# A change to a kernel

A Trainium2 kernel in Tile for eight cores. Each change is traced through the code before it is run; then its result is given, and at the end why.

## The inputs

From the reference program:

~~~python
kernel_name = 'mk_decoder_postln_d1_seqx_r4_31ab53'
~~~

The reference program's inputs, by name, type and shape, before any split over the cores:

~~~text
x: bfloat16 [4, 512, 512]
ctx_2048: bfloat16 [4, 512, 512]
L0_attn_ln_g: bfloat16 [512]
L0_attn_ln_b: bfloat16 [512]
L0_attn_Wq: bfloat16 [512, 512]
L0_attn_bq: bfloat16 [512]
L0_attn_Wk: bfloat16 [512, 512]
L0_attn_bk: bfloat16 [512]
L0_attn_Wv: bfloat16 [512, 512]
L0_attn_bv: bfloat16 [512]
L0_attn_Wo: bfloat16 [512, 512]
L0_attn_bo: bfloat16 [512]
L0_ffn_router_weight: bfloat16 [512, 64]
L0_ffn_gate_proj: bfloat16 [64, 512, 192]
L0_ffn_up_proj: bfloat16 [64, 512, 192]
L0_ffn_down_proj: bfloat16 [64, 192, 512]
~~~

## The kernel

This version passes the check below. Parts that the changes do not touch are left out, as marked.

~~~python
import numpy as np
import concourse.bass as bass
import concourse.tile as tile
from concourse import mybir
BF = mybir.dt.bfloat16
F16 = mybir.dt.float16
F32 = mybir.dt.float32
I32 = mybir.dt.int32
U32 = mybir.dt.uint32
ALU = mybir.AluOpType
AF = mybir.ActivationFunctionType
AX = mybir.AxisListType.X
GROUPS = [list(range(8))]
NEG = -1.0e9
SCALE = 1.0 / float(np.sqrt(32.0))
def input_shard_spec():
    b = ("core_a", "core_b")
    e = ("core_a", "core_b", "hbm")
    return {
        "x": (b, None, None),
        "ctx_2048": (b, None, None),
        "L0_ffn_gate_proj": (e, None, None),
        "L0_ffn_up_proj": (e, None, None),
        "L0_ffn_down_proj": (e, None, None),
    }
def _consts():
# ... lines 27 to 32 left out
    iotas = np.tile(np.repeat(np.arange(16.0), 8), 16)[None, :].repeat(128, 0)
# ... lines 34 to 44 left out
    trash = np.tile(2049.0 + p[:, None] + 128.0 * np.arange(2)[None, :], (1, 8))
    return cb.astype(np.float32), ch.astype(np.float32), trash.astype(np.float32)
def kernel(tc, ins, outs):
    nc = tc.nc
# ... lines 49 to 54 left out
    for c in range(8):
        aux[c, 1, :, 0:128] = NEG if c % 2 == 0 else 0.0
        aux[c, 2, :, 128:256] = 0.0 if c % 2 == 0 else NEG
    import ml_dtypes
    cb_d = nc.inline_tensor(cb_np, name="cst_b")
# ... lines 60 to 63 left out
    with contextlib.ExitStack() as es:
        W = es.enter_context(tc.sbuf_pool(name="w", bufs=1))
        wk = es.enter_context(tc.sbuf_pool(name="wk", bufs=2))
        es_at = contextlib.ExitStack()
        AT = es_at.enter_context(tc.sbuf_pool(name="at", bufs=1))
        ps = es.enter_context(tc.psum_pool(name="ps", bufs=1))
        def pa(name, shape=(128, 512), dt=F32):
            return ps.tile(list(shape), dt, tag="a", bufs=3, name=name)
        def pb(name):
            return ps.tile([128, 1024], F32, tag="b", bufs=2, name=name)
        om = ps.tile([128, 512], F32, tag="o", bufs=1, name="om")
        EV = mybir.EngineType
        es_m = contextlib.ExitStack()
# ... lines 77 to 79 left out
        wu = W.tile([128, 512], BF, name="wu")
        nc.vector.memset(wu[:], 0.0)
        half = W.tile([128, 4], F32, name="half")
# ... lines 83 to 87 left out
        xk = AT.tile([128, 4, 512], BF, name="xk")
        for i in range(4):
            xd = nc.sync.dma_start(out=xk[:, i, :], in_=ins["x"][0, bass.ds(blk[i], 128), :])
        id32 = W.tile([128, 128], F32, name="id32")
        nc.scalar.dma_start(out=id32[:], in_=cb_d[:, 0:128])
        gb = W.tile([128, 2, 4], BF, name="gb")
        nc.scalar.dma_start(out=gb[:, 0, :], in_=ins["L0_attn_ln_g"][:].rearrange("(p k) -> p k", k=4))
        nc.scalar.dma_start(out=gb[:, 1, :], in_=ins["L0_attn_ln_b"][:].rearrange("(p k) -> p k", k=4))
        def wload(name, eng, pat="(p k) n -> p k n"):
            t = AT.tile([128, 4, 512], BF, tag=name, name=name)
            kw = {"k": 4} if "(p k)" in pat else {"m": 4}
            eng.dma_start(out=t[:], in_=ins[name][:, :].rearrange(pat, **kw))
            return t
        st1 = AT.tile([128, 16, 768], BF, name="st1")
        st2 = AT.tile([128, 16, 768], BF, name="st2")
# ... lines 103 to 105 left out
        cb = W.tile([128, 512], BF, name="cb")
# ... lines 107 to 111 left out
        brow = AT.tile([12, 128], BF, name="brow")
        for i, n in enumerate(("bq", "bk", "bv")):
            nc.sync.dma_start(out=brow[4 * i:4 * i + 4, :], in_=ins["L0_attn_" + n][:].rearrange("(m p) -> m p", m=4))
        ctx = AT.tile([128, 4, 512], BF, name="ctx")
# ... lines 116 to 118 left out
        gbf = W.tile([128, 2, 4], F32, name="gbf")
        vh = AT.tile([128, 4, 16, 33], BF, name="vh")
        vl = AT.tile([128, 4, 16, 33], BF, name="vl")
        v2 = AT.tile([128, 4, 16, 33], BF, name="v2")
        pg = nc.dram_tensor("pg", [2304, 512], BF)
        xg = nc.dram_tensor("xg", [2048, 512], BF)
        def warm(n):
            for _ in range(n):
                nc.tensor.matmul(om[:, 392:512], wu[:, 0:128], wu[:, 0:120], start=True, stop=True)
        def ln_rs(mv):
            rs = wk.tile([128, 1], F32, tag="rs", bufs=8, name="rs")
            nc.gpsimd.tensor_scalar_add(rs[:], mv[:, 1:2], 1e-5)
            nc.gpsimd.tensor_tensor(rs[:], rs[:], half[:, 0:1], ALU.pow)
            return rs
        def ln_stats(y):
            st = wk.tile([128, 6], F32, tag="st", bufs=4, name="st")
            nc.vector.bn_stats(st[:], y)
            mv = wk.tile([128, 2], F32, tag="mv", bufs=8, name="mv")
            nc.vector.bn_aggr(mv[:], st[:])
            return mv, ln_rs(mv)
        def ln_apply(dst, y, mv, rs):
            nc.vector.tensor_scalar(dst, y, mv[:, 0:1], rs[:, 0:1], ALU.subtract, ALU.mult)
        warm(70)
        xn = AT.tile([128, 4, 512], F32, tag="A", name="xn")
        mv4 = wk.tile([128, 4, 2], F32, bufs=1, name="mv4")
        rs4 = wk.tile([128, 4], F32, bufs=1, name="rs4")
        nb4 = wk.tile([128, 4], F32, bufs=1, name="nb4")
        def stats4(i):
            st = wk.tile([128, 6], F32, tag="st", bufs=4, name="st")
            nc.vector.bn_stats(st[:], xk[:, i, :])
            nc.vector.bn_aggr(mv4[:, i, :], st[:])
        def rs_nb(i, n):
            r = rs4[:, i:i + n]
            nc.gpsimd.tensor_scalar_add(r, mv4[:, i:i + n, 1], 1e-5)
            nc.gpsimd.tensor_tensor(r, r, half[:, 0:n], ALU.pow)
        def nb_xn(i, n):
            nc.vector.scalar_tensor_tensor(nb4[:, i:i + n], mv4[:, i:i + n, 0], -1.0, rs4[:, i:i + n], ALU.mult, ALU.mult)
            for j in range(i, i + n):
                nc.scalar.activation(out=xn[:, j, :], in_=xk[:, j, :], func=AF.Identity, scale=rs4[:, j:j + 1], bias=nb4[:, j:j + 1])
# ... lines 158 to 168 left out
        xh = AT.tile([128, 4, 512], BF, tag="B", name="xh")
        xl = AT.tile([128, 4, 512], BF, tag="C", name="xl")
        for k in range(4):
# ... lines 172 to 176 left out
            if k:
                warm(2)
            nc.scalar.activation(out=xh[:, k, :], in_=tp[:], func=AF.Identity, scale=gbf[:, 0, k:k + 1])
            nc.vector.scalar_tensor_tensor(xl[:, k, :], tp[:], gbf[:, 0, k:k + 1], xh[:, k, :], ALU.mult, ALU.subtract)
        bps = pa("bps", [128, 12], BF)
        nc.tensor.transpose(bps[:], brow[:], ident[0:12, 0:12])
        bcol = W.tile([128, 12], F32, name="bcol")
        nc.vector.tensor_copy(bcol[:], bps[:])
        cbp = om[:, 0:12]
        def bias(i, w_):
            for m in range(4):
                for k in range(4):
                    nc.tensor.matmul(cbp[:, 4 * i + m:4 * i + m + 1], w_[:, k, 128 * m:128 * (m + 1)], gb[:, 1, k:k + 1], start=(k == 0), stop=(k == 3))
        bias(0, wq)
        bias(1, wkk)
        nc.vector.tensor_tensor(bcol[:, 0:8], bcol[:, 0:8], cbp[:, 0:8], ALU.add)
        wo = wload("L0_attn_Wo", nc.scalar, "(m p) n -> p m n")
        borow = AT.tile([1, 512], BF, name="borow")
        nc.scalar.dma_start(out=borow[:], in_=ins["L0_attn_bo"][:].rearrange("(o n) -> o n", o=1))
        wr = W.tile([128, 4, 64], BF, name="wr")
# ... lines 197 to 203 left out
        dn = [AT.tile([128, 4, 768], BF, tag=f"D{i}", name=f"dn{i}") for i in range(3)]
        def own(t, k):
            return t[:, k, :].rearrange("p (a o t) -> p a o t", a=2, o=2)[:, :, 0, :]
        st1v = st1[:].rearrange("p (m r) t -> p m r t", r=4)
        for mp in range(2):
            ms = slice(2 * mp, 2 * mp + 2)
            for m in (2 * mp, 2 * mp + 1):
                kp = pb("kp")
                cols = slice(128 * m, 128 * (m + 1))
                for k in range(4):
                    nc.tensor.matmul(kp[:, 0:512], wkk[:, k, cols], xh[:, k, :], start=(k == 0), stop=False)
                    nc.tensor.matmul(kp[:, 0:512], wkk[:, k, cols], xl[:, k, :], start=False, stop=(k == 3))
                for k in range(4):
                    qo = kp[:, 512:768].rearrange("p (a t) -> p a t", a=2)
                    nc.tensor.matmul(qo, wq[:, k, cols], own(xh, k), start=(k == 0), stop=False)
                    nc.tensor.matmul(qo, wq[:, k, cols], own(xl, k), start=False, stop=(k == 3))
                nc.scalar.activation(out=dn[0][:, m, 256:768], in_=kp[:, 0:512], func=AF.Identity, bias=bcol[:, 4 + m:5 + m])
                nc.vector.scalar_tensor_tensor(dn[1][:, m, 256:768], kp[:, 0:512], bcol[:, 4 + m:5 + m], dn[0][:, m, 256:768], ALU.add, ALU.subtract)
                nc.gpsimd.tensor_copy(dn[2][:, m, 256:768], dn[0][:, m, 256:768])
                nc.scalar.activation(out=dn[0][:, m, 0:256], in_=kp[:, 512:768], func=AF.Identity, bias=bcol[:, m:m + 1])
                nc.vector.scalar_tensor_tensor(dn[2][:, m, 0:256], kp[:, 512:768], bcol[:, m:m + 1], dn[0][:, m, 0:256], ALU.add, ALU.subtract)
                nc.gpsimd.tensor_copy(dn[1][:, m, 0:256], dn[0][:, m, 0:256])
            for b3 in range(3):
                for r in range(4):
                    eng = (nc.scalar if mp == 0 else nc.sync, nc.gpsimd, nc.sync)[b3]
                    eng.dma_start(out=st1v[32 * b3:32 * b3 + 32, ms, r, :], in_=dn[b3][32 * r:32 * r + 32, ms, :])
        cT = AT.tile([128, 4, 512], BF, tag="A", name="cT")
        st2v = st2[:].rearrange("p (m r) t -> p m r t", r=4)
        def ctxt(m):
            tp = pa("tpc", [128, 512], BF)
            for i in range(4):
                nc.tensor.transpose(tp[:, 128 * i:128 * (i + 1)], ctx[:, i, 128 * m:128 * (m + 1)], ident)
            nc.scalar.copy(cT[:, m, :], tp[:])
            if m == 3:
                for r in range(4):
                    for row in (0, 32):
                        nc.gpsimd.dma_start(out=st2v[row:row + 32, :, r, 256:768], in_=cT[32 * r:32 * r + 32, :, :])
        vps = {}
        def vproj(i, half_):
            if half_ == 0:
                vps[i] = pa("vp")
            vp = vps[i]
            for k in (0, 1) if half_ == 0 else (2, 3):
                nc.tensor.matmul(vp[:], xh[:, k, 128 * i:128 * (i + 1)], wv[:, k, :], start=(k == 0), stop=False)
                nc.tensor.matmul(vp[:], xl[:, k, 128 * i:128 * (i + 1)], wv[:, k, :], start=False, stop=(k == 3))
            if half_ == 1:
                vp3 = vp[:].rearrange("p (h d) -> p h d", h=16)
                nc.scalar.copy(vh[:, i, :, 0:32], vp3)
                nc.vector.tensor_tensor(vl[:, i, :, 0:32], vp3, vh[:, i, :, 0:32], ALU.subtract)
        def vbias():
            bias(2, wv)
            nc.vector.tensor_tensor(bcol[:, 8:12], bcol[:, 8:12], cbp[:, 8:12], ALU.add)
            for m in range(4):
                nc.vector.tensor_copy(bvr[:, 0, m, :], bcol[:, 8 + m:9 + m].to_broadcast([128, 128]))
                nc.vector.tensor_scalar(bvr[:, 1, m, :], bvr[:, 0, m, :], -1.0, bcol[:, 8 + m:9 + m], ALU.mult, ALU.add)
        nc.gpsimd.memset(v2[:, :, :, 32:33], 1.0)
        for i in range(4):
            nc.gpsimd.tensor_copy(v2[:, i, :, 0:32], ctx[:, i, :].rearrange("p (h d) -> p h d", h=16))
        gw = W.tile([128, 8, 4, 192], BF, name="gw")
        uw = W.tile([128, 8, 4, 192], BF, name="uw")
        d0 = W.tile([128, 8, 512], BF, name="d0")
        d1 = W.tile([128, 8, 512], BF, name="d1")
        gu1 = W.tile([128, 8, 4, 128], BF, name="gu1")
        ch = W.tile([128, 2336], F16, name="ch")
        trash = W.tile([128, 16], F32, name="trash")
        nc.gpsimd.dma_start(out=ch[:], in_=ch_d[:, :])
        nc.gpsimd.dma_start(out=trash[:], in_=tr_d[:, :])
        bvr = AT.tile([128, 2, 4, 128], BF, name="bvr")
        def g_load(q):
            e2 = slice(2 * q, 2 * q + 2)
            nc.sync.dma_start(out=gw[:, e2], in_=ins["L0_ffn_gate_proj"][e2, :, :].rearrange("e (p k) n -> p e k n", k=4))
            nc.gpsimd.tensor_copy(gu1[:, e2, :, 0:64], gw[:, e2, :, 128:192])
        def u_load(q):
            e2 = slice(2 * q, 2 * q + 2)
            nc.sync.dma_start(out=uw[:, e2], in_=ins["L0_ffn_up_proj"][e2, :, :].rearrange("e (p k) n -> p e k n", k=4))
            nc.gpsimd.tensor_copy(gu1[:, e2, :, 64:128], uw[:, e2, :, 128:192])
        def d_load(q):
            e4 = slice(4 * q, 4 * q + 4)
            nc.sync.dma_start(out=d0[:, e4], in_=ins["L0_ffn_down_proj"][e4, 0:128, :].rearrange("e p n -> p e n"))
            nc.sync.dma_start(out=d1[0:64, e4], in_=ins["L0_ffn_down_proj"][e4, 128:192, :].rearrange("e p n -> p e n"))
        def z_load(a, n):
            nc.sync.dma_start(out=pg[128 * a:128 * (a + n), :].rearrange("(a p) d -> p a d", p=128), in_=wu[:].unsqueeze(1).to_broadcast([128, n, 512]))
# ... lines 286 to 295 left out
        class Attention:
            def __init__(self, sx, r0, vs, post):
                self.sx, self.r0, self.vs, self.post = sx, r0, vs, post
                self.nm, self.P = {}, {}
            def q(self, hd, a):
                return self.sx[:, hd, 128 * a:128 * a + 128]
            def k(self, hd, lo, hi):
                return self.sx[:, hd, 256 + lo:256 + hi]
            def p1(self, a, u):
                g, c = u // 4, u % 4
                if c == 0:
                    self.nm[a, g] = wk.tile([128, 8 if a == 0 else 4], BF, tag=f"nm{a}", bufs=3, name="nm")
                xa = pa("s1")
                if a == 0:
                    for j in range(2):
                        hd = 2 * u + j
                        nc.tensor.matmul(xa[:, 256 * j:256 * j + 256], self.q(hd, 0), self.k(hd, 0, 256), start=True, stop=True)
                        nc.tensor.matmul(xa[:, 256 * j:256 * j + 128], ident, tri, start=False, stop=True, skip_group_check=True)
                    nc.vector.reduce_max(self.nm[a, g][:, 2 * c:2 * c + 2], xa[:].rearrange("p (j k) -> p j k", j=2), axis=AX, negate=True)
                else:
                    nc.tensor.matmul(xa[:], self.q(u, 1), self.k(u, 0, 512), start=True, stop=True)
                    nc.tensor.matmul(xa[:, 256:384], ident, tri, start=False, stop=True, skip_group_check=True)
                    nc.vector.reduce_max(self.nm[a, g][:, c:c + 1], xa[:], axis=AX, negate=True)
            def row(self, a, g):
                n = 8 if a == 0 else 4
                mt = om[0:n, 264:392]
                nc.tensor.matmul(mt, self.nm[a, g][:], ident, start=True, stop=True)
                mts = wk.tile([8, 128], BF, tag="mts", bufs=3, name="mts")
                nc.vector.tensor_copy(mts[0:n, :], mt)
                rd = nc.sync.dma_start(out=self.sx[self.r0:self.r0 + 1, n * g:n * g + n, 128 * a:128 * a + 128], in_=mts[0:n, :])
                with tc.issue_after(rd.ins):
                    paced.pop(0)()
            def s2(self, a, u):
                tt = pb("s2")
                nk = 2 if a == 0 else 4
                for j in range(8 // nk):
                    hd = 8 // nk * u + j
                    for kb in range(nk):
                        c0 = 128 * (nk * j + kb)
                        nc.tensor.matmul(tt[:, c0:c0 + 128], self.k(hd, 128 * kb, 128 * kb + 128), self.q(hd, a), start=True, stop=True)
                        if kb == 2 * a:
                            nc.tensor.matmul(tt[:, c0:c0 + 128], tri, ident, start=False, stop=True, skip_group_check=True)
                t = AT.tile([128, 1024], F16, tag="pT", bufs=5, name="pT")
                nc.scalar.activation(out=t[:], in_=tt[:], func=AF.Exp, scale=SCALE)
                self.P[a, u] = t
            def av(self, a, g):
                n, nk = (8, 2) if a == 0 else (4, 4)
                o0 = 0 if a == 0 else 132 * (g % 2)
                o = om[:, o0:o0 + 33 * n].rearrange("p (i d) -> p i d", i=n)
                for i in range(n):
                    src = self.P[a, 2 * g + 2 * i // n]
                    i2 = i % (n // 2)
                    c, tot = 0, nk * len(self.vs)
                    for kb in range(nk):
                        c0 = 128 * (nk * i2 + kb)
                        for v_ in self.vs:
                            nc.tensor.matmul(o[:, i, :], src[:, c0:c0 + 128], v_[:, kb, n * g + i, :], start=(c == 0), stop=(c == tot - 1))
                            c += 1
                rc = wk.tile([128, 8, 1], F32, tag="rc", bufs=2, name="rc")
                nc.vector.reciprocal(rc[:, 0:n], o[:, :, 32:33])
                aof = wk.tile([128, 256], F32, tag="aof", bufs=2, name="aof")
                nc.vector.tensor_tensor(aof[:, 0:32 * n].rearrange("p (i d) -> p i d", i=n), o[:, :, 0:32], rc[:, 0:n].to_broadcast([128, n, 32]), ALU.mult)
                self.post(a, g, aof[:, 0:32 * n])
        aoT = AT.tile([128, 4, 2, 2, 128], BF, tag="B", name="aoT")
        hls = {}
        def post1(a, g, aof):
            w_ = 256 if a == 0 else 128
            hl = wk.tile([128, 2, 256], BF, tag="hl", bufs=4, name="hl")
            nc.scalar.copy(hl[:, 0, 0:w_], aof)
            nc.vector.tensor_tensor(hl[:, 1, 0:w_], aof, hl[:, 0, 0:w_], ALU.subtract)
            for m in range(w_ // 128):
                hls[a, w_ // 128 * g + m] = hl[:, :, 128 * m:128 * m + 128]
        xr = AT.tile([128, 2, 512], F32, tag="L0_attn_Wk", name="xr")
        xrp = AT.tile([128, 2, 2, 512], BF, tag="L0_attn_Wq", name="xrp")
        def resid():
            cps = pa("cps")
            for m in range(4):
                for f in range(2):
                    nc.tensor.matmul(cps[:], bvr[:, f, m, :], wo[:, m, :], start=(m == 0 and f == 0), stop=False)
            nc.tensor.matmul(cps[:], cb[0:1, 384:512], borow[:], start=False, stop=True)
            for a in range(2):
                nc.vector.tensor_tensor(xr[:, a, :], cps[:], xk[:, 2 * a, :], ALU.add)
                nc.gpsimd.tensor_copy(xrp[:, a, 0, :], xr[:, a, :])
                nc.gpsimd.tensor_tensor(xrp[:, a, 1, :], xr[:, a, :], xrp[:, a, 0, :], ALU.subtract)
        yps = {}
        def aot(a, ms):
            tp = pa("tpo", [128, 4, 2, 128], BF)
            for i, m in enumerate(ms):
                for f in range(2):
                    nc.tensor.transpose(tp[:, i, f, :], hls[a, m][:, f, :], ident)
            nc.scalar.copy(aoT[:, ms[0]:ms[-1] + 1, a], tp[:, 0:len(ms)])
        def wom(a, ms):
            if 0 in ms:
                yps[a] = pa("yp")
                for f in range(2):
                    nc.tensor.matmul(yps[a][:], ident, xrp[:, a, f, :], start=(f == 0), stop=False)
            for m in ms:
                for f in range(2):
                    nc.tensor.matmul(yps[a][:], aoT[:, m, a, f, :], wo[:, m, :], start=False, stop=(m == 3 and f == 1))
        x1 = AT.tile([128, 2, 512], F32, tag="A", name="x1")
        x1hls = AT.tile([128, 2, 16, 64], BF, tag="D0", name="x1hls")
        def ln1(a):
            yp = yps[a]
            mv, rs = ln_stats(yp[:])
            nb = wk.tile([128, 1], F32, tag="nb", bufs=4, name="nb")
            nc.vector.scalar_tensor_tensor(nb[:], mv[:, 0:1], -1.0, rs[:], ALU.mult, ALU.mult)
            v = lambda t: t.rearrange("p (h d) -> p h d", h=16)
            nc.scalar.activation(out=x1hls[:, a, :, 0:32], in_=v(yp[:]), func=AF.Identity, scale=rs[:, 0:1], bias=nb[:, 0:1])
            ln_apply(x1[:, a, :], yp[:], mv, rs)
            nc.vector.tensor_tensor(x1hls[:, a, :, 32:64], v(x1[:, a, :]), x1hls[:, a, :, 0:32], ALU.subtract)
        def x1t(a):
            for g in range(2):
                tq = pa("tpq", [64, 8, 128], BF)
                for i in range(8):
                    nc.tensor.transpose(tq[:, i, :], x1hls[:, a, 8 * g + i, :], ident)
                (nc.scalar.copy if g == 0 else nc.vector.tensor_copy)(st2[0:64, 8 * g:8 * g + 8, 128 * a:128 * a + 128], tq[:])
        y2 = AT.tile([128, 2, 512], F32, tag="L0_attn_Wv", name="y2")
        ysts = wk.tile([128, 2, 4, 6], F32, bufs=1, name="ysts")
        def post2(a, g, aof):
            w_ = 256 if a == 0 else 128
            cols = slice(w_ * g, w_ * g + w_)
            (nc.vector if a == 1 and g == 3 else nc.gpsimd).tensor_tensor(y2[:, a, cols], aof, x1[:, a, cols], ALU.add)
            nc.vector.bn_stats(ysts[:, a, g, :], y2[:, a, cols])
        x2f = W.tile([128, 2, 512], F32, name="x2f")
        x2 = W.tile([128, 2, 512], BF, name="x2")
        x2T = AT.tile([128, 4, 256], F32, tag="C", name="x2T")
        wr32 = W.tile([128, 4, 64], F32, name="wr32")
        nc.gpsimd.tensor_copy(wr32[:], wr[:])
        wt = W.tile([128, 8, 2, 8], BF, name="wt")
        m8 = W.tile([128, 2, 8], F32, name="m8")
        nm = W.tile([128, 2], F32, name="nmr")
        sm = W.tile([128, 2], F32, name="sm")
        ex = W.tile([128, 2, 64], F32, name="ex")
        em = W.tile([128, 2, 64], F32, name="em")
        def ln2(a):
            mv = wk.tile([128, 2], F32, tag="mv", bufs=8, name="mv")
            nc.vector.bn_aggr(mv[:], ysts[:, a, 0:2 + 2 * a, :].rearrange("p m s -> p (m s)"))
            rs = ln_rs(mv)
            ln_apply(x2f[:, a, :], y2[:, a, :], mv, rs)
        def x2t(a):
            tq = pa("tpr", [128, 4, 128])
            for k in range(4):
                nc.tensor.transpose(tq[:, k, :], x2f[:, a, k::4], id32[:])
            nc.scalar.copy(x2T[:, :, 128 * a:128 * (a + 1)], tq[:])
            nc.gpsimd.tensor_copy(x2[:, a, :], x2f[:, a, :])
        def router(a):
            lp = pa("lp", [128, 64])
            for k in range(4):
                nc.tensor.matmul(lp[:], x2T[:, k, 128 * a:128 * (a + 1)], wr32[:, k, :], start=(k == 0), stop=(k == 3))
            nc.vector.max(m8[:, a, :], lp[:])
            nc.vector.tensor_scalar_mul(nm[:, a:a + 1], m8[:, a, 0:1], -1.0)
            nc.scalar.activation(out=ex[:, a, :], in_=lp[:], func=AF.Exp, bias=nm[:, a:a + 1])
            nc.vector.tensor_scalar_max(ex[:, a, :], ex[:, a, :], 1e-30)
            nc.vector.scalar_tensor_tensor(em[:, a, :], lp[:], m8[:, a, 7:8], ex[:, a, :], ALU.is_ge, ALU.mult, accum_out=sm[:, a:a + 1])
            nc.vector.reciprocal(sm[:, a:a + 1], sm[:, a:a + 1])
            nc.vector.tensor_scalar_mul(wt[:, :, a, :], em[:, a, :].rearrange("p (s e) -> p s e", s=8), sm[:, a:a + 1])
        s_, c_ = Attention(st1, 96, (vh, vl), post1), Attention(st2, 64, (v2,), post2)
        plan = [
            ("V00 V01 Q0 Q1 V10 Q2 Q3 V11 P0 P1 R00 P2 P3 V20 Q4 Q5 R10 S00 Q6 V21 S01 Q7 C0 P4 P5 A00 R01 P6 S10 P7 V30 P8 S11 V31 P9 R11 S02", s_),
            ("P10 C1 P11 A10 S03 VB P12 R12 S12 P13 A01 P14 C2 S13 P15 RS T00 A11 C3 R13 S14 T01 S15 W0 N0 A12 S16 S17", s_),
            ("X0", s_), ("Q0 Q1", c_), ("A13 T10 W10", s_), ("Q2 Q3", c_), ("T11 W11 N1", s_), ("Q4 Q5 R00 Q6 Q7 S00 R01 S01", c_),
            ("X1", s_), ("P0 P1 S02 P2 S03 P3 A00 P4 R10 P5 A01 P6 P7 S10 P8 R11 P9 L0 S11 P10 P11 S12 M0 A10 P12 R12 P13 S13 O0 P14 A11 P15 S14 R13 S15 A12 S16 S17 A13 L1", c_),
        ]
        for ops, at in plan:
            for op in ops.split():
                k_, v_ = op[0], op[1:]
                if op == "VB":
                    vbias()
                elif op == "RS":
                    resid()
                elif k_ == "P":
                    at.p1(1, int(v_))
                elif k_ == "Q":
                    at.p1(0, int(v_))
                elif k_ == "R":
                    at.row(int(v_[0]), int(v_[1]))
                elif k_ == "S":
                    at.s2(int(v_[0]), int(v_[1]))
                elif k_ == "A":
                    at.av(int(v_[0]), int(v_[1]))
                elif k_ == "C":
                    ctxt(int(v_))
                elif k_ == "V":
                    vproj(int(v_[0]), int(v_[1]))
                elif k_ == "T":
                    aot(int(v_[0]), {"00": [0, 1], "01": [2, 3], "10": [0, 1, 2], "11": [3]}[v_])
                elif k_ == "W":
                    wom(int(v_[0]), {"0": [0, 1, 2, 3], "10": [0, 1, 2], "11": [3]}[v_])
                elif k_ == "N":
                    ln1(int(v_))
                elif k_ == "X":
                    x1t(int(v_))
                elif k_ == "L":
                    ln2(int(v_))
                elif k_ == "M":
                    x2t(int(v_))
                elif k_ == "O":
                    router(int(v_))
        warm(10)
        x2t(1)
        warm(4)
        router(1)
        warm(28)
        sj = wk.tile([128, 1], F32, name="sj")
        nc.scalar.activation(out=sj[:], in_=sm[:, 1:2], func=AF.Silu)
        wall = W.tile([128, 8, 2, 8], BF, name="wall")
        with tc.collective(replica_groups=GROUPS, shared_outs=[wall[:], xg[:, :]], sems=3) as cc:
# ... lines 503 to 505 left out
            for a in range(2):
                incs.append(cc.remote_dma_broadcast_einops(xg[1024 * a:1024 * (a + 1), :], x2[:, a, :], remote_sem=cc.sems[1 + a],
                                                           repeat="R p d -> S (R p) d"))
            cc.wait_inc(cc.sems[0], i1, acquire=[wall[:]])
# ... lines 510 to 512 left out
        MO = es.enter_context(tc.sbuf_pool(name="mo", bufs=1, reuse_waits="tile"))
        x2l = MO.tile([128, 2, 512], BF, name="x2l")
        for a in range(2):
            nc.gpsimd.tensor_tensor(x2l[:, a, :], x2f[:, a, :], x2[:, a, :], ALU.subtract)
        wl = W.tile([128, 16, 8], F16, name="wl")
        mk = W.tile([128, 16, 8], BF, name="mk")
        wv4 = wall[:].rearrange("p (b h) a e -> p b h a e", h=2)
        for bk, (hh, a) in enumerate(((0, 0), (1, 0), (1, 1), (0, 1))):
            nc.vector.tensor_single_scalar(mk[:].rearrange("p (b k) e -> p b k e", k=4)[:, :, bk, :], wv4[:, :, hh, a, :], 0.0, ALU.is_gt)
        pp = pa("pos")
        nc.tensor.matmul(pp[:, 0:128], ustr, mk[:].rearrange("p c e -> p (c e)"), start=True, stop=False)
        for c in range(15):
            nc.tensor.matmul(pp[:, 8 * (c + 1):128].rearrange("p (c e) -> p c e", e=8), ones,
                             mk[:, c:c + 1, :].to_broadcast([128, 15 - c, 8]), start=False, stop=(c == 14))
        for bk, (hh, a) in enumerate(((0, 0), (1, 0), (1, 1), (0, 1))):
            nc.vector.tensor_copy(wl[:].rearrange("p (b k) e -> p b k e", k=4)[:, :, bk, :], wv4[:, :, hh, a, :])
        off = W.tile([128, 128], F32, name="off")
        nc.vector.tensor_scalar(off[:], mk[:].rearrange("p c e -> p (c e)"), -4096.0, 4096.0, ALU.mult, ALU.add)
        pi = W.tile([128, 128], I32, name="pi")
        nc.vector.tensor_tensor(pi[:], pp[:, 0:128], off[:], ALU.add)
        hi_i = W.tile([128, 2, 128], I32, name="hi_i")
        nc.vector.tensor_single_scalar(hi_i[:, 0, :], pi[:], 4, ALU.arith_shift_right)
        nc.vector.tensor_single_scalar(hi_i[:, 1, :], pi[:], 15, ALU.bitwise_and)
        hl16 = W.tile([128, 2, 128], F16, name="hl16")
        nc.vector.tensor_copy(hl16[:], hi_i[:])
        H = MO.tile([128, 16, 128], F16, name="H")
        L = MO.tile([128, 16, 128], F16, name="L")
        RW = MO.tile([128, 2, 16, 128], F16, name="RW")
# ... lines 541 to 548 left out
        for f in range(2):
            D = pa("D", [128, 128])
# ... lines 551 to 553 left out
        E2 = MO.tile([128, 2, 8, 2, 16], F16, name="E2")
        E3 = MO.tile([128, 2, 16, 16], F32, name="E3")
        S = W.tile([128, 2, 16], F32, name="S")
        gidx = W.tile([128, 16], U32, name="gidx")
        tz = W.tile([128, 16], F32, name="tz")
        sidx = W.tile([128, 16], U32, name="sidx")
        S2 = pa("S2")
        for f in range(2):
            nc.vector.tensor_tensor(E2[:, f], Ds[f][:].rearrange("p (s e o) -> p e o s", e=8, o=1).to_broadcast([128, 8, 2, 16]),
                                    emask.unsqueeze(3).to_broadcast([128, 8, 2, 16]), ALU.mult)
            nc.tensor.matmul(S2[:, 256 * f:256 * f + 256], rmat, E2[:, f].rearrange("p e b s -> p (e b s)"), start=True, stop=True)
            nc.vector.tensor_tensor(E3[:, f], S2[:, 256 * f:256 * f + 256].rearrange("p (x s) -> p x s", s=16), lomask.unsqueeze(1).to_broadcast([128, 16, 16]), ALU.mult)
            nc.vector.reduce_sum(S[:, f, :], E3[:, f], axis=AX)
            if f == 0:
                nc.vector.tensor_scalar(gidx[:], S[:, 0, :], -1.0, 0.0, ALU.add, ALU.max)
                warm(24)
        nc.vector.scalar_tensor_tensor(tz[:], S[:, 0, :], 0.0, trash[:], ALU.is_equal, ALU.mult)
        nc.vector.scalar_tensor_tensor(sidx[:], S[:, 0, :], -1.0, tz[:], ALU.add, ALU.add)
        es_x = contextlib.ExitStack()
        es_x.enter_context(tc.manual_schedule(engines={EV.Pool}))
        xs, xeTs, gps, hs_, scat = {}, {}, {}, {}, {}
        hbuf = [MO.tile([128, 512], BF, name=f"hbuf{i}") for i in range(3)]
        for i in range(3):
            nc.vector.memset(hbuf[i][64:128, 256:512], 0.0)
        def gather(e):
            for b in range(2):
                xs[e, b] = MO.tile([128, 512], BF, tag="xs", bufs=16, name="xs")
                nc.gpsimd.indirect_dma_start(out=xs[e, b][:], out_offset=None, in_=xg[:, :],
                                             in_offset=bass.IndirectOffsetOnAxis(ap=gidx[:, 2 * e + b:2 * e + b + 1], axis=0))
        def xpose(e):
            tp = pa("tpe", [128, 4, 256], BF)
            for b in range(2):
                for k in range(4):
                    nc.tensor.transpose(tp[:, k, 128 * b:128 * (b + 1)], xs[e, b][:, k::4], ident)
            xeTs[e] = MO.tile([128, 4, 256], BF, tag="xeT", bufs=3, name="xeT")
            nc.vector.tensor_copy(xeTs[e][:], tp[:])
        def gateup(e):
            gp = pb("gp")
            for w_, off_ in ((gw[:, e, :, 0:128], 0), (uw[:, e, :, 0:128], 256), (gu1[:, e], 512)):
                for k in range(4):
                    nc.tensor.matmul(gp[:, off_:off_ + 256], w_[:, k, :], xeTs[e][:, k, :], start=(k == 0), stop=(k == 3))
            s0 = MO.tile([128, 512], BF, tag="s0", bufs=2, name="s0")
            hh = hbuf[e % 3]
            nc.scalar.activation(out=s0[:, 0:256], in_=gp[:, 0:256], func=AF.Silu)
            nc.vector.tensor_tensor(hh[:, 0:256], s0[:, 0:256], gp[:, 256:512], ALU.mult)
            nc.scalar.activation(out=s0[0:64, 256:512], in_=gp[0:64, 512:768], func=AF.Silu)
            nc.vector.tensor_tensor(hh[0:64, 256:512], s0[0:64, 256:512], gp[64:128, 512:768], ALU.mult)
            hs_[e] = hh
        def down(e):
            for b in range(2):
                yp = pa("yp2")
                nc.tensor.matmul(yp[:], hs_[e][:, 128 * b:128 * b + 128], d0[:, e, :], start=True, stop=False)
                nc.tensor.matmul(yp[:], hs_[e][:, 256 + 128 * b:256 + 128 * b + 128], d1[:, e, :], start=False, stop=True)
                ys = MO.tile([128, 512], BF, tag="ys", bufs=12, name="ys")
                nc.scalar.activation(out=ys[:], in_=yp[:], func=AF.Copy, scale=S[:, 1, 2 * e + b:2 * e + b + 1])
                scat[e, b] = ys
        def scatter(e):
            first = None
            for b in range(2):
                c = 2 * e + b
                di = nc.gpsimd.indirect_dma_start(out=pg[:, :], out_offset=bass.IndirectOffsetOnAxis(ap=sidx[:, c:c + 1], axis=0),
                                                  in_=scat[e, b][:], in_offset=None, compute_op=ALU.add)
                if b == 1:
                    tc.declare_no_dep(di.ins, first.ins, reason="the two halves of an expert hold different tokens")
                first = di
# ... lines 619 to 632 left out
        part = MO.tile([128, 2, 8, 512], BF, name="part")
# ... lines 634 to 647 left out
        xo = MO.tile([128, 2, 512], BF, name="xo")
# ... lines 649 to 656 left out
        fin = MO.tile([128, 2, 8, 512], BF, name="fin")
# ... lines 658 to 670 left out
~~~

## The check

Each version is built for the chip and then run in the instruction-level simulator with its race detector on. The run must end, and the outputs must be finite and agree with the reference within bounds. A version can fail by a data race, a semaphore race, a deadlock, NaN or inf, wrong values, a read of memory that it has not written, or a refusal by the build. The simulator fills memory that was never written with NaN and refuses most reads of bytes that still belong to an earlier tile. Tile gives a tile its slot at its first write; tiles of one tag take their slots in the order in which the code first writes them, while other ready work may be reordered; a deadlock over slots is found when the kernel is built. The race detector takes semaphore waits and drains, with what follows from them, as order. Queue order serves between TensorE's matmuls and transposes, except in the row-tile case below; on another engine it does not order a compute instruction's write after an earlier compute instruction's read, whatever the distance. It also counts as data races, when nothing orders them, two engines on one PSUM bank and 32-partition quadrant, reads included; two matmuls from different row tiles of one tiling mode into one bank and quadrant; and two Pool instructions in which different Q7 cores both read or both write the same 16 partitions, the cores being counted from each operand's start partition. A wait on an engine's compute instruction covers its earlier compute instructions. Most reads of SBUF or PSUM bytes last written under another tensor's name are refused, padding included.

## Change 1, to the kernel above

~~~diff
--- before.py
+++ after.py
@@ -69,8 +69,10 @@
         ps = es.enter_context(tc.psum_pool(name="ps", bufs=1))
         def pa(name, shape=(128, 512), dt=F32):
             return ps.tile(list(shape), dt, tag="a", bufs=3, name=name)
-        def pb(name):
-            return ps.tile([128, 1024], F32, tag="b", bufs=2, name=name)
+        def pb(name, shape=(128, 512), dt=F32):
+            return ps.tile(list(shape), dt, tag="b", bufs=3, name=name)
+        def py(name):
+            return ps.tile([128, 512], F32, tag="y", bufs=1, name=name)
         om = ps.tile([128, 512], F32, tag="o", bufs=1, name="om")
         EV = mybir.EngineType
         es_m = contextlib.ExitStack()
@@ -208,29 +210,29 @@
         for mp in range(2):
             ms = slice(2 * mp, 2 * mp + 2)
             for m in (2 * mp, 2 * mp + 1):
-                kp = pb("kp")
+                kp, qp = pa("kp"), pb("qp")
                 cols = slice(128 * m, 128 * (m + 1))
                 for k in range(4):
-                    nc.tensor.matmul(kp[:, 0:512], wkk[:, k, cols], xh[:, k, :], start=(k == 0), stop=False)
-                    nc.tensor.matmul(kp[:, 0:512], wkk[:, k, cols], xl[:, k, :], start=False, stop=(k == 3))
+                    nc.tensor.matmul(kp[:], wkk[:, k, cols], xh[:, k, :], start=(k == 0), stop=False)
+                    nc.tensor.matmul(kp[:], wkk[:, k, cols], xl[:, k, :], start=False, stop=(k == 3))
                 for k in range(4):
-                    qo = kp[:, 512:768].rearrange("p (a t) -> p a t", a=2)
+                    qo = qp[:, 0:256].rearrange("p (a t) -> p a t", a=2)
                     nc.tensor.matmul(qo, wq[:, k, cols], own(xh, k), start=(k == 0), stop=False)
                     nc.tensor.matmul(qo, wq[:, k, cols], own(xl, k), start=False, stop=(k == 3))
-                nc.scalar.activation(out=dn[0][:, m, 256:768], in_=kp[:, 0:512], func=AF.Identity, bias=bcol[:, 4 + m:5 + m])
-                nc.vector.scalar_tensor_tensor(dn[1][:, m, 256:768], kp[:, 0:512], bcol[:, 4 + m:5 + m], dn[0][:, m, 256:768], ALU.add, ALU.subtract)
+                nc.scalar.activation(out=dn[0][:, m, 256:768], in_=kp[:], func=AF.Identity, bias=bcol[:, 4 + m:5 + m])
+                nc.vector.scalar_tensor_tensor(dn[1][:, m, 256:768], kp[:], bcol[:, 4 + m:5 + m], dn[0][:, m, 256:768], ALU.add, ALU.subtract)
                 nc.gpsimd.tensor_copy(dn[2][:, m, 256:768], dn[0][:, m, 256:768])
-                nc.scalar.activation(out=dn[0][:, m, 0:256], in_=kp[:, 512:768], func=AF.Identity, bias=bcol[:, m:m + 1])
-                nc.vector.scalar_tensor_tensor(dn[2][:, m, 0:256], kp[:, 512:768], bcol[:, m:m + 1], dn[0][:, m, 0:256], ALU.add, ALU.subtract)
+                nc.scalar.activation(out=dn[0][:, m, 0:256], in_=qp[:, 0:256], func=AF.Identity, bias=bcol[:, m:m + 1])
+                nc.vector.scalar_tensor_tensor(dn[2][:, m, 0:256], qp[:, 0:256], bcol[:, m:m + 1], dn[0][:, m, 0:256], ALU.add, ALU.subtract)
                 nc.gpsimd.tensor_copy(dn[1][:, m, 0:256], dn[0][:, m, 0:256])
             for b3 in range(3):
                 for r in range(4):
                     eng = (nc.scalar if mp == 0 else nc.sync, nc.gpsimd, nc.sync)[b3]
                     eng.dma_start(out=st1v[32 * b3:32 * b3 + 32, ms, r, :], in_=dn[b3][32 * r:32 * r + 32, ms, :])
-        cT = AT.tile([128, 4, 512], BF, tag="A", name="cT")
+        cT = AT.tile([128, 4, 512], BF, tag="D1", name="cT")
         st2v = st2[:].rearrange("p (m r) t -> p m r t", r=4)
         def ctxt(m):
-            tp = pa("tpc", [128, 512], BF)
+            tp = pb("tpc", [128, 512], BF)
             for i in range(4):
                 nc.tensor.transpose(tp[:, 128 * i:128 * (i + 1)], ctx[:, i, 128 * m:128 * (m + 1)], ident)
             nc.scalar.copy(cT[:, m, :], tp[:])
@@ -241,7 +243,7 @@
         vps = {}
         def vproj(i, half_):
             if half_ == 0:
-                vps[i] = pa("vp")
+                vps[i] = pb("vp")
             vp = vps[i]
             for k in (0, 1) if half_ == 0 else (2, 3):
                 nc.tensor.matmul(vp[:], xh[:, k, 128 * i:128 * (i + 1)], wv[:, k, :], start=(k == 0), stop=False)
@@ -303,7 +305,7 @@
                 return self.sx[:, hd, 256 + lo:256 + hi]
             def p1(self, a, u):
                 g, c = u // 4, u % 4
-                if c == 0:
+                if (a, g) not in self.nm:
                     self.nm[a, g] = wk.tile([128, 8 if a == 0 else 4], BF, tag=f"nm{a}", bufs=3, name="nm")
                 xa = pa("s1")
                 if a == 0:
@@ -328,14 +330,14 @@
             def s2(self, a, u):
                 tt = pb("s2")
                 nk = 2 if a == 0 else 4
-                for j in range(8 // nk):
-                    hd = 8 // nk * u + j
+                for j in range(4 // nk):
+                    hd = 4 // nk * u + j
                     for kb in range(nk):
                         c0 = 128 * (nk * j + kb)
                         nc.tensor.matmul(tt[:, c0:c0 + 128], self.k(hd, 128 * kb, 128 * kb + 128), self.q(hd, a), start=True, stop=True)
                         if kb == 2 * a:
                             nc.tensor.matmul(tt[:, c0:c0 + 128], tri, ident, start=False, stop=True, skip_group_check=True)
-                t = AT.tile([128, 1024], F16, tag="pT", bufs=5, name="pT")
+                t = AT.tile([128, 512], F16, tag="pT", bufs=10, name="pT")
                 nc.scalar.activation(out=t[:], in_=tt[:], func=AF.Exp, scale=SCALE)
                 self.P[a, u] = t
             def av(self, a, g):
@@ -343,8 +345,8 @@
                 o0 = 0 if a == 0 else 132 * (g % 2)
                 o = om[:, o0:o0 + 33 * n].rearrange("p (i d) -> p i d", i=n)
                 for i in range(n):
-                    src = self.P[a, 2 * g + 2 * i // n]
-                    i2 = i % (n // 2)
+                    src = self.P[a, 4 * g + 4 * i // n]
+                    i2 = i % (n // 4)
                     c, tot = 0, nk * len(self.vs)
                     for kb in range(nk):
                         c0 = 128 * (nk * i2 + kb)
@@ -368,7 +370,7 @@
         xr = AT.tile([128, 2, 512], F32, tag="L0_attn_Wk", name="xr")
         xrp = AT.tile([128, 2, 2, 512], BF, tag="L0_attn_Wq", name="xrp")
         def resid():
-            cps = pa("cps")
+            cps = py("cps")
             for m in range(4):
                 for f in range(2):
                     nc.tensor.matmul(cps[:], bvr[:, f, m, :], wo[:, m, :], start=(m == 0 and f == 0), stop=False)
@@ -379,14 +381,14 @@
                 nc.gpsimd.tensor_tensor(xrp[:, a, 1, :], xr[:, a, :], xrp[:, a, 0, :], ALU.subtract)
         yps = {}
         def aot(a, ms):
-            tp = pa("tpo", [128, 4, 2, 128], BF)
+            tp = pb("tpo", [128, 4, 2, 128], BF)
             for i, m in enumerate(ms):
                 for f in range(2):
                     nc.tensor.transpose(tp[:, i, f, :], hls[a, m][:, f, :], ident)
             nc.scalar.copy(aoT[:, ms[0]:ms[-1] + 1, a], tp[:, 0:len(ms)])
         def wom(a, ms):
             if 0 in ms:
-                yps[a] = pa("yp")
+                yps[a] = py("yp")
                 for f in range(2):
                     nc.tensor.matmul(yps[a][:], ident, xrp[:, a, f, :], start=(f == 0), stop=False)
             for m in ms:
@@ -405,7 +407,7 @@
             nc.vector.tensor_tensor(x1hls[:, a, :, 32:64], v(x1[:, a, :]), x1hls[:, a, :, 0:32], ALU.subtract)
         def x1t(a):
             for g in range(2):
-                tq = pa("tpq", [64, 8, 128], BF)
+                tq = pb("tpq", [64, 8, 128], BF)
                 for i in range(8):
                     nc.tensor.transpose(tq[:, i, :], x1hls[:, a, 8 * g + i, :], ident)
                 (nc.scalar.copy if g == 0 else nc.vector.tensor_copy)(st2[0:64, 8 * g:8 * g + 8, 128 * a:128 * a + 128], tq[:])
@@ -433,13 +435,13 @@
             rs = ln_rs(mv)
             ln_apply(x2f[:, a, :], y2[:, a, :], mv, rs)
         def x2t(a):
-            tq = pa("tpr", [128, 4, 128])
+            tq = pb("tpr", [128, 4, 128])
             for k in range(4):
                 nc.tensor.transpose(tq[:, k, :], x2f[:, a, k::4], id32[:])
             nc.scalar.copy(x2T[:, :, 128 * a:128 * (a + 1)], tq[:])
             nc.gpsimd.tensor_copy(x2[:, a, :], x2f[:, a, :])
         def router(a):
-            lp = pa("lp", [128, 64])
+            lp = pb("lp", [128, 64])
             for k in range(4):
                 nc.tensor.matmul(lp[:], x2T[:, k, 128 * a:128 * (a + 1)], wr32[:, k, :], start=(k == 0), stop=(k == 3))
             nc.vector.max(m8[:, a, :], lp[:])
@@ -450,47 +452,38 @@
             nc.vector.reciprocal(sm[:, a:a + 1], sm[:, a:a + 1])
             nc.vector.tensor_scalar_mul(wt[:, :, a, :], em[:, a, :].rearrange("p (s e) -> p s e", s=8), sm[:, a:a + 1])
         s_, c_ = Attention(st1, 96, (vh, vl), post1), Attention(st2, 64, (v2,), post2)
-        plan = [
-            ("V00 V01 Q0 Q1 V10 Q2 Q3 V11 P0 P1 R00 P2 P3 V20 Q4 Q5 R10 S00 Q6 V21 S01 Q7 C0 P4 P5 A00 R01 P6 S10 P7 V30 P8 S11 V31 P9 R11 S02", s_),
-            ("P10 C1 P11 A10 S03 VB P12 R12 S12 P13 A01 P14 C2 S13 P15 RS T00 A11 C3 R13 S14 T01 S15 W0 N0 A12 S16 S17", s_),
-            ("X0", s_), ("Q0 Q1", c_), ("A13 T10 W10", s_), ("Q2 Q3", c_), ("T11 W11 N1", s_), ("Q4 Q5 R00 Q6 Q7 S00 R01 S01", c_),
-            ("X1", s_), ("P0 P1 S02 P2 S03 P3 A00 P4 R10 P5 A01 P6 P7 S10 P8 R11 P9 L0 S11 P10 P11 S12 M0 A10 P12 R12 P13 S13 O0 P14 A11 P15 S14 R13 S15 A12 S16 S17 A13 L1", c_),
-        ]
-        for ops, at in plan:
-            for op in ops.split():
-                k_, v_ = op[0], op[1:]
-                if op == "VB":
-                    vbias()
-                elif op == "RS":
-                    resid()
-                elif k_ == "P":
-                    at.p1(1, int(v_))
-                elif k_ == "Q":
-                    at.p1(0, int(v_))
-                elif k_ == "R":
-                    at.row(int(v_[0]), int(v_[1]))
-                elif k_ == "S":
-                    at.s2(int(v_[0]), int(v_[1]))
-                elif k_ == "A":
-                    at.av(int(v_[0]), int(v_[1]))
-                elif k_ == "C":
-                    ctxt(int(v_))
-                elif k_ == "V":
-                    vproj(int(v_[0]), int(v_[1]))
-                elif k_ == "T":
-                    aot(int(v_[0]), {"00": [0, 1], "01": [2, 3], "10": [0, 1, 2], "11": [3]}[v_])
-                elif k_ == "W":
-                    wom(int(v_[0]), {"0": [0, 1, 2, 3], "10": [0, 1, 2], "11": [3]}[v_])
-                elif k_ == "N":
-                    ln1(int(v_))
-                elif k_ == "X":
-                    x1t(int(v_))
-                elif k_ == "L":
-                    ln2(int(v_))
-                elif k_ == "M":
-                    x2t(int(v_))
-                elif k_ == "O":
-                    router(int(v_))
+        plan = """
+            s.VB s.V10 s.V00 s.RS s.Q1 s.Q2 s.Q3 s.V01 s.Q0 s.V11 s.Q5 s.Q6 s.R00 s.Q4 s.Q7 s.V20 s.P0 s.P7 s.V21 s.R01 s.S01 s.P3
+            s.S02 s.S03 s.P4 s.S00 s.P14 s.V30 s.S05 s.A00 s.S04 s.S07 s.P1 s.S06 s.P6 s.P5 s.P8 s.A01 s.P2 s.R11 s.T00 s.P10 s.V31
+            s.P12 s.C3 s.T01 s.R10 s.P9 s.S17 s.P11 s.W0 s.S10 s.N0 s.R12 s.S11 s.S13 s.S12 s.P13 s.S14 s.P15 s.S15 s.A10 s.R13
+            s.S16 s.S18 s.S111 w4 s.S19 s.S110 w8 s.S114 s.A11 s.S115 s.S112 s.S113 s.A12 s.X0 s.A13 s.T10 s.C2 c.Q6 s.W10 s.T11
+            c.Q7 c.Q3 s.W11 c.Q0 s.N1 c.Q2 c.Q5 s.C1 s.C0 c.Q4 c.Q1 w17 c.R01 w22 s.X1 c.R00 w3 c.S04 c.S05 c.S07 c.P4 c.P0 c.P1
+            c.S06 c.P9 c.S01 c.P3 c.P2 c.S02 c.P7 c.A01 c.P5 c.S00 c.R10 c.P10 c.P6 c.S03 c.P11 c.P8 c.R11 c.P13 c.S11 c.S12 c.P14
+            c.S13 c.R12 c.P15 c.S10 c.P12 c.S14 c.S16 c.S15 c.A00 c.S17 c.S19 c.R13 c.S111 c.S110 c.A10 c.S18 c.L0 w11 c.A11 c.S113
+            c.S112 c.S115 c.A12 c.S114 c.M0 c.A13 c.O0 c.L1 w47 w9
+        """
+        for op in plan.split():
+            if op[0] == "w":
+                warm(int(op[1:]))
+                continue
+            at = s_ if op[0] == "s" else c_
+            k_, v_ = op[2], op[3:]
+            if v_ == "B":
+                vbias()
+            elif v_ == "S":
+                resid()
+            elif k_ == "P":
+                at.p1(1, int(v_))
+            elif k_ == "Q":
+                at.p1(0, int(v_))
+            elif k_ in "RSAV":
+                {"R": at.row, "S": at.s2, "A": at.av, "V": vproj}[k_](int(v_[0]), int(v_[1:]))
+            elif k_ == "T":
+                aot(int(v_[0]), {"00": [0, 1], "01": [2, 3], "10": [0, 1, 2], "11": [3]}[v_])
+            elif k_ == "W":
+                wom(int(v_[0]), {"0": [0, 1, 2, 3], "10": [0, 1, 2], "11": [3]}[v_])
+            else:
+                {"C": ctxt, "N": ln1, "X": x1t, "L": ln2, "M": x2t, "O": router}[k_](int(v_))
         warm(10)
         x2t(1)
         warm(4)
@@ -588,16 +581,16 @@
             xeTs[e] = MO.tile([128, 4, 256], BF, tag="xeT", bufs=3, name="xeT")
             nc.vector.tensor_copy(xeTs[e][:], tp[:])
         def gateup(e):
-            gp = pb("gp")
-            for w_, off_ in ((gw[:, e, :, 0:128], 0), (uw[:, e, :, 0:128], 256), (gu1[:, e], 512)):
+            gp, gq = pb("gp"), pb("gq", [128, 256])
+            for w_, dst in ((gw[:, e, :, 0:128], gp[:, 0:256]), (uw[:, e, :, 0:128], gp[:, 256:512]), (gu1[:, e], gq[:])):
                 for k in range(4):
-                    nc.tensor.matmul(gp[:, off_:off_ + 256], w_[:, k, :], xeTs[e][:, k, :], start=(k == 0), stop=(k == 3))
+                    nc.tensor.matmul(dst, w_[:, k, :], xeTs[e][:, k, :], start=(k == 0), stop=(k == 3))
             s0 = MO.tile([128, 512], BF, tag="s0", bufs=2, name="s0")
             hh = hbuf[e % 3]
             nc.scalar.activation(out=s0[:, 0:256], in_=gp[:, 0:256], func=AF.Silu)
             nc.vector.tensor_tensor(hh[:, 0:256], s0[:, 0:256], gp[:, 256:512], ALU.mult)
-            nc.scalar.activation(out=s0[0:64, 256:512], in_=gp[0:64, 512:768], func=AF.Silu)
-            nc.vector.tensor_tensor(hh[0:64, 256:512], s0[0:64, 256:512], gp[64:128, 512:768], ALU.mult)
+            nc.scalar.activation(out=s0[0:64, 256:512], in_=gq[0:64, :], func=AF.Silu)
+            nc.vector.tensor_tensor(hh[0:64, 256:512], s0[0:64, 256:512], gq[64:128, :], ALU.mult)
             hs_[e] = hh
         def down(e):
             for b in range(2):
~~~

### Trace

1. The diff, in order.
- `pb` becomes one-bank tiles, tag "b", 3 buffers; `py` is new, tag "y", 1 buffer.
- Projection: `kp` moves to `pa`, and the query half moves to `qp` from `pb`.
- `cT` moves from tag "A" to tag "D1"; `tpc` moves to `pb`. `vp` moves to `pb`.
- `p1`: `nm` is made at the first use of `(a, g)` rather than at `c == 0`.
- `s2`/`av`: a unit is 512 columns, `pT` is `[128, 512]` with 10 buffers, four units per group.
- `cps` and `yp` move to `py`; `tpo`, `tpq`, `tpr`, `lp` move to `pb`.
- The plan is a reordered string with `w` warm-up entries and a new dispatcher.
- `gateup`: `gp` plus `gq` replace the two-bank tile.

2. PSUM banks. Before: 3 (a) + 2×2 (b) + 1 (o) = 8. After: 3 (a) + 3 (b) + 1 (y) + 1 (o) = 8. The Trainium skill gives 8 banks per partition, so the total fits exactly. The largest tiles are `[128, 512]` F32 and `[128, 4, 2, 128]` BF, 2048 bytes each. Nothing overflows.

3. SBUF. `pT` was 5×2048 bytes and is now 10×1024, unchanged. `cT` needs 4096 bytes in the D1 slot, sized 6144 by `dn1`. Tag "A" still holds `xn` and `x1`. No growth appears.

4. Unit arithmetic in `s2` and `av`. For a=0, nk=2: a unit holds 2 heads, `hd = 2u + j`. In `av(0,1)`, i=0 uses unit 4, i=7 uses 4 + 28//8 = 7, and `i2 = i % 2`; head 8+7 = 15 is unit 7, j=1. For a=1, nk=4: one head per unit, i=3 uses 4g+3, `i2 = i % 1 = 0`. The indices agree.

5. Dispatcher. "s.S111" gives `v_ = "111"`, hence a=1, u=11. "s.VB" gives `v_ = "B"`, "s.RS" gives "S". "w47" warms. All operations parse.

6. `pT` slots: can more than 10 be live? In the s part the highest count is 9, before A11. In the c part after A01, S01 and S02 remain; S00, S03, S11, S12, S13, S10, S14, S16, S15 make 11 before A00. The S15 exp must wait for A00's matmuls, which need only units 00 to 03, already exponentiated. TensorE does not wait for the S15 exp to reach A00, so the slot is freed.

7. `nm1` slots, 3 buffers. In s the first writes are P0 (g0), P7 (g1), P14 (g3), then P8 (g2). P8's `reduce_max` needs a fourth slot before any printed R1x. The earliest release is R11's matmul, and P4 to P7 all precede P8, so R11's data does not depend on P8. R11 shares `om` with A01, whose VectorE reads follow P8's reduce in code. Those reads do not depend on the reduce and may be reordered ahead as ready work; a deadlock would arise only if VectorE's order were pinned. The lines after `es_m = contextlib.ExitStack()` are left out, so this stays a possibility, not a finding.

8. `aoT` takes tag "B" from `xh`. T00 comes before V31, the last reader of `xh`. T00's copy waits on V31's matmuls; `vp` for V30 already holds its b slot and V31 takes no new one, so TensorE can reach it. P10's score tile sits in tag "a". This closes without a cycle.

9. Tag "y": `cps`, then `yp` for W0, read by N0, then `yp` for W10/W11, read by N1. One slot is enough in that order.

10. Row order. R00 in s follows Q0 to Q3, R01 follows Q4 to Q7; in c both follow all eight Q. R10 follows P0 to P3 and R13 follows P12 to P15 in each part. L0 follows A00 and A01, and L1 follows all A1x. These close.

11. `ctxt` under the new order. The unchanged body is `nc.scalar.copy(cT[:, m, :], tp[:])`, then `if m == 3:` the loop `nc.gpsimd.dma_start(out=st2v[row:row + 32, :, r, 256:768], in_=cT[32 * r:32 * r + 32, :, :])`. That DMA takes all four m. The old plan ran C0, C1, C2, C3, so at m=3 all of `cT` was written. The new string runs "s.P12 s.C3 s.T01", then "s.C2" after T10, then "s.C1 s.C0" after c.Q5. Does anything else write `cT` before C3? Every printed write is that one scalar copy.

12. First trip: C3 writes `cT[:, 3, :]` only. Its eight DMAs then read `cT[32r:32r+32, 0:3, :]`, which no instruction has written under the name `cT`. The slot is D1, so those bytes were last written under `dn1` (at m columns 0 to 767 of each 768-wide row); bytes 0 to 3071 of the 4096 per partition lie in that old tile. Tracing by bytes cannot order the DMA after C2, C1 and C0, since these come later in code and count as writes after a read. This read of another tensor's bytes is refused.

13. The later trips do not mend it: C2, C1 and C0 write `cT` and start no DMA. Context keys of heads 0 to 11 never arrive in `st2`; c.Q3 (heads 6, 7) and c.Q0 would use garbage.

14. `gateup`: `gp` takes 512 columns and `gq` 256, two b slots per expert out of three. `gq[64:128, :]` is the up half's tail, matching `gu1`'s 64:128. One PSUM input per VectorE instruction, so this is legal.

15. Weighing. The certain fault is the DMA inside C3, which reads three quarters of `cT` before anything has written it, on every schedule. A slot deadlock through `nm1` is only possible and rests on an unseen scheduling mode; if it existed the build would meet it first. The forecast is a refused read of memory that holds another tile's data.

Verdict before the run: it reads memory that it has not written, or goes out of bounds (chance of passing: 4 in 100).

### Result

The version read memory that it had not written, or went out of bounds.

~~~text
concourse.bass_interp.WorkerFailure: Worker process crashed during simulation: 1 (exit code 1), 2 (exit code 1), 3 (exit code 1), 4 (exit code 1), 5 (exit code 1), 6 (exit code 1), 7 (exit code 1), 8 (exit code 1)
Worker 1 raised RuntimeError: Attempt to read data for sbuf tensor cT_473 (id: 40) accessed memory that's potentially conflicting with
- dn1_351 (line 206, id: 38)
(The other workers' errors are in this exception's `raised`, and on stderr.)
~~~

## Trying a fix

Steps 11 and 12 found it: the eight DMAs under `if m == 3:` run with C3, the first trip, and read `cT` (`cT_473`) blocks 0 to 2, bytes last written as `dn1_351` in slot D1. C3 must come last, yet before c.Q6.

~~~diff
--- before.py
+++ after.py
@@ -456,7 +456,7 @@
             s.VB s.V10 s.V00 s.RS s.Q1 s.Q2 s.Q3 s.V01 s.Q0 s.V11 s.Q5 s.Q6 s.R00 s.Q4 s.Q7 s.V20 s.P0 s.P7 s.V21 s.R01 s.S01 s.P3
             s.S02 s.S03 s.P4 s.S00 s.P14 s.V30 s.S05 s.A00 s.S04 s.S07 s.P1 s.S06 s.P6 s.P5 s.P8 s.A01 s.P2 s.R11 s.T00 s.P10 s.V31
-            s.P12 s.C3 s.T01 s.R10 s.P9 s.S17 s.P11 s.W0 s.S10 s.N0 s.R12 s.S11 s.S13 s.S12 s.P13 s.S14 s.P15 s.S15 s.A10 s.R13
-            s.S16 s.S18 s.S111 w4 s.S19 s.S110 w8 s.S114 s.A11 s.S115 s.S112 s.S113 s.A12 s.X0 s.A13 s.T10 s.C2 c.Q6 s.W10 s.T11
-            c.Q7 c.Q3 s.W11 c.Q0 s.N1 c.Q2 c.Q5 s.C1 s.C0 c.Q4 c.Q1 w17 c.R01 w22 s.X1 c.R00 w3 c.S04 c.S05 c.S07 c.P4 c.P0 c.P1
+            s.P12 s.C0 s.T01 s.R10 s.P9 s.S17 s.P11 s.W0 s.S10 s.N0 s.R12 s.S11 s.S13 s.S12 s.P13 s.S14 s.P15 s.S15 s.A10 s.R13
+            s.S16 s.S18 s.S111 w4 s.S19 s.S110 w8 s.S114 s.A11 s.S115 s.S112 s.S113 s.A12 s.X0 s.A13 s.T10 s.C1 s.C2 s.C3 c.Q6 s.W10 s.T11
+            c.Q7 c.Q3 s.W11 c.Q0 s.N1 c.Q2 c.Q5 c.Q4 c.Q1 w17 c.R01 w22 s.X1 c.R00 w3 c.S04 c.S05 c.S07 c.P4 c.P0 c.P1
             c.S06 c.P9 c.S01 c.P3 c.P2 c.S02 c.P7 c.A01 c.P5 c.S00 c.R10 c.P10 c.P6 c.S03 c.P11 c.P8 c.R11 c.P13 c.S11 c.S12 c.P14
             c.S13 c.R12 c.P15 c.S10 c.P12 c.S14 c.S16 c.S15 c.A00 c.S17 c.S19 c.R13 c.S111 c.S110 c.A10 c.S18 c.L0 w11 c.A11 c.S113
~~~

All four `cT` blocks are now written before the DMAs of C3, and those precede every context score, including c.Q3 and c.Q0. Operation and row counts stay unchanged. Each moved `tpc` takes one b slot and frees it after its copy. The build already accepted the other slot orders, so the `nm1` worry of step 7 did not stop it. A second fault later in the reordered string, unseen because the run ended early, is the main risk. Chance of passing: 80 in 100.

The patched version passed the check.

The run confirms that with C3 last and ahead of c.Q6 the version passes; it was not run on a chip. The patch cures the fault and keeps the rest of the change. It gives up the placing of C1 and C0 among the context `Q` steps. The test `m == 3` in `ctxt` still holds only for a plan that keeps C3 last. No run tested keeping C3 last without placing it before c.Q6.

## Why change 1 failed

`ctxt` uses the argument m = 3 as a stand-in for "all four blocks are written". The first kernel's plan, C0, C1, C2, C3, made that true; nothing in `ctxt` itself enforces it. The check's stated rule refuses most reads of bytes last written under another tensor's name, and this DMA's read is one of them.

This is a cure, and a chip would be harmed by the failing version: by the code, the later calls start no DMA, so the context keys of heads 0 to 11 never reach `st2`.

The trace in hindsight. The forecast of the trace was right. Steps 11 to 13 decided it, and they hold. The recount gives the same 4096 bytes for `cT`, 3072 of them unwritten, and eight DMAs; 9 and then 11 `pT` units in step 6 also stand.

Step 7 left a deadlock open because it rested on left-out lines. All workers reached simulation, so the build met no slot deadlock in the failing version. The patched version keeps that `nm1` order, with P0, P7, P14 and P8 ahead of R11, and the eleventh `pT` unit before c.A00, and it passes.

To carry over. When a plan string is reordered, look in each called function for a test on its argument, such as `if m == 3:`, that fires work for the whole set, and check that the other calls come before it and that consumers come after.
